# A change to a kernel

A Trainium2 kernel in raw Bass. Each change is traced through the code before it is run; then its result is given, and at the end why.

## The inputs

From the reference program:

~~~python
kernel_name = 'mk_xattn_ffn_d1_seqx_r4_061e3f'
~~~

The reference program's inputs, by name, type and shape:

~~~text
x: float32 [16, 100, 512]
ctx_2048: float32 [16, 361, 512]
itok_BxS_0_1023: int32 [16, 100]
L0_xattn_W_kvc: float32 [512, 128]
L0_xattn_W_dq: float32 [512, 192]
L0_xattn_W_uq: float32 [192, 2048]
L0_xattn_W_qr: float32 [192, 1024]
L0_xattn_W_uk: float32 [128, 2048]
L0_xattn_W_kr: float32 [128, 64]
L0_xattn_W_uv: float32 [128, 2048]
L0_xattn_W_o: float32 [2048, 512]
L0_ffn_gate_w: float32 [1408, 512]
L0_ffn_up_w: float32 [1408, 512]
L0_ffn_down_w: float32 [512, 1408]
L0_ffn_gate_s: float32 [1408]
L0_ffn_up_s: float32 [1408]
L0_ffn_down_s: float32 [512]
~~~

## The kernel

This version passes the check below. Parts that the changes do not touch are left out, as marked.

~~~python
from contextlib import ExitStack
import numpy as np
import concourse.bass as bass
from concourse import mybir
F32 = mybir.dt.float32
F32R = mybir.dt.float32r
I32 = mybir.dt.int32
BF16 = mybir.dt.bfloat16
ALU = mybir.AluOpType
ACT = mybir.ActivationFunctionType
AX = mybir.AxisListType
P = 128
NB, LQ, LK, D = 16, 100, 361, 512
H, HD, R = 16, 128, 64
KVC, QC = 128, 192
LOOKBACK = 8
WIN = LOOKBACK + 1
# ... lines 18 to 21 left out
KC = D // P
TOK = NB * LQ
GQ = 7
GK = GQ * WIN
HALF = P // 2
GR = P
GROUPS = 3
GSTART = (0, 13, 26)
STEP = 40
STEPS = 8
TB = STEP * STEPS
BLOCKS = TOK // TB
BG = STEPS * GROUPS
ALLG = BLOCKS * BG
PERIOD = 5
HH = H // 2
SR = GQ * HH
SK = 2 * SR
LT = 80
NLT = TB // LT
ROW = KVC + R
KT = 3
# ... lines 44 to 55 stand in the diff
    def __call__(self, b, k):
        return b * self.per + k
def build(nc, a):
    with ExitStack() as whole:
        def sb(name, shape, dt=F32, stack=whole):
# ... lines 61 to 67 stand in the diff
        rows = sb("rows", [LT, NLT, D])
        with ExitStack() as plain:
            rowsT32 = sb("rowsT32", [P, KC, TB], F32, plain)
# ... lines 71 to 73 left out
        ln_q = NormStage("lnq", sb, sem, rows, rowsT32, None, ps, ident)
        ln_f = NormStage("lnf", sb, sem, rows, rowsT, four, ps, ident)
# ... lines 76 to 80 left out
        qc_mm = sem("qc_mm")
        ffn = {}
        with ExitStack() as places:
# ... lines 84 to 91 left out
                ffn["raw"] = sb("ffn_raw", [P, IC, WR], F32, plain)
            ffn["lo"] = sb("ffn_lo", [P, IC, WR], F32R, places)
            ffn["hi_front"] = sb("hi_front", [P, FRONT, WR], F32R, places)
            ffn["unread"] = sb("unread", [P, WR], F32, places)
        w = {}
        for name, shape, dt in (
            ("wvo_hi", [P, H, D], F32R), ("wvo_lo", [P, H, D], F32R),
            ("wl_hi", [P, H, P], F32R), ("wl_lo", [P, H, P], F32R), ("wl_2", [P, H, P], F32R),
            ("wr_hi", [P, H, R], F32R), ("wr_lo", [P, H, R], F32R), ("wr_2", [P, H, R], F32R),
# ... lines 101 to 107 stand in the diff
        build_setup(nc, a, w, ps, ident, table, rows, rowsT32, four32, ln_q, qc_mm)
        with ExitStack() as ctx:
            with nc.Block() as block:
                shared = build_attention(nc, block, ctx, a, w, ffn, ps, ident, table, x1, rows, rowsT32, four,
                                         ln_q, ln_f, sums, qc_mm)
                build_ffn(nc, block, ctx, a, ffn, ps, ident, x1, rows, rowsT, four, ln_f, sums, scale, shared,
                          low_mass, low_any, low_flag)
def compress(pe, b, m, w, rowsT, ps, ln, qc_mm):
    pe.wait_ge(ln.hi_ok, Count(NLT)(b, NLT))
    for c in range(KC):
        last = pe.matmul(ps[:, m, 0:TB], w["wdq"][:, c, m * P:(m + 1) * P], rowsT[:, c, :],
                         start=(c == 0), stop=(c == KC - 1))
    last.then_inc(qc_mm, 1)
def build_setup(nc, a, w, ps, ident, table, rows, rowsT, four, ln, qc_mm):
    with ExitStack() as ctx:
        def sb(name, shape, dt=F32, stack=ctx):
            return stack.enter_context(nc.sbuf_tensor(name, shape, dt))
        def sem(name):
            return ctx.enter_context(nc.semaphore(name))
        RAWS = 4
        UQ, UK, UV, QR, WO = 0, 2 * P, 3 * P, 4 * P, 5 * P
        HW = WO + D
        with ExitStack() as plain:
            raw = [sb(f"ctx_raw{i}", [P, KC, TROWS], F32, plain) for i in range(RAWS)]
        lo = [sb(f"ctx_lo{i}", [P, KC, TROWS], F32R) for i in range(RAWS)]
# ... lines 133 to 145 stand in the diff
        part = [sb(f"tab_part{i}", [P, KT, ROW]) for i in range(2)]
        tab = [sb(f"tab{i}", [P, KT, ROW]) for i in range(2)]
        segh = sb("segh", [P, ALLG], I32)
# ... lines 149 to 155 stand in the diff
        sink = sb("sink", [P, KT, R])
        wkv_raw = four[:, :, 0:ROW]
        wkvcT = four[:, :, ROW:ROW + P]
        wkr = sb("wkr", [P, R])
        wkv = sb("wkv", [P, KC, 2 * ROW], F32R)
        hw = [sb(f"head_w{i}", [P, HW]) for i in range(2)]
        w_in, kr_in, seg_in, rk_in, const_in, mask_in = (
            sem(s) for s in ("w_in", "kr_in", "seg_in", "rk_in", "const_in", "mask_in"))
        ctx_in = [sem(f"ctx_in{i}") for i in range(RAWS)]
        hw_in = [sem(f"head_in{i}") for i in range(2)]
        fold, fold_ev, wkv_hi, wkv_lo = (sem(s) for s in ("fold", "fold_ev", "wkv_hi", "wkv_lo"))
        pad, sums, mean, ctx_hi, ctx_lo = (sem(s) for s in ("pad", "sums", "mean", "ctx_hi", "ctx_lo"))
        mm, part_ev, tab_sum, rope_c, rope_s, tab_done = (
            sem(s) for s in ("mm", "part_ev", "tab_sum", "rope_c", "rope_s", "tab_done"))
# ... lines 170 to 176 stand in the diff
                turn(n, 0, n)
            with eng.Fori(1, NB // 4) as q:
                for i in range(4):
                    turn(4 * q + i, q, i)
        with nc.Block() as block:
            @block.sync
            def _(sp):
                def load_ctx(n, i):
                    sp.dma_start(raw[i][:, :, 0:LK], a["ctxT"][bass.ds(n, 1), :, :, :].rearrange("o p c k -> (o p) c k")
                                 ).then_inc(ctx_in[i], 16)
                def load_head(n, i):
                    sp.dma_start(hw[i][:, :], a["head_w"][bass.ds(n, 1), :, :].rearrange("o p c -> (o p) c")
                                 ).then_inc(hw_in[i], 16)
                sp.dma_start(wkvcT, a["wkvcT"].rearrange("p (c k) -> p c k", c=KC)).then_inc(kr_in, 16)
# ... lines 191 to 197 stand in the diff
                load_ctx(1, 1)
                load_head(0, 0)
                sp.dma_start(rows[:, :, :], a["x"][0:TB, :].rearrange("(t p) d -> p t d", p=LT)).then_inc(x_in, 16)
# ... lines 201 to 213 left out
                    sp.wait_ge(r_lo, 2 * n - 2)
                    load_head(n, n % 2)
                sp.wait_ge(const_in, 80)
# ... lines 217 to 222 stand in the diff
                pool.dma_start(w["mask"][:, :], a["mask"]).then_inc(const_in, 16)
                pool.dma_start(w["cosq"][:, :, :], a["cosq"]).then_inc(const_in, 16)
# ... lines 225 to 231 stand in the diff
                    for hf in range(2):
                        pool.tensor_tensor(rc[:, :, 32 * hf:32 * hf + 32], t[:, :, KVC + 32 * hf:KVC + 32 * hf + 32],
                                           cosk[:, :, :], ALU.mult).then_inc(rope_c, 1)
                        pool.tensor_tensor(rs[:, :, 32 * hf:32 * hf + 32],
                                           t[:, :, KVC + 32 - 32 * hf:KVC + 64 - 32 * hf],
                                           sink[:, :, 32 * hf:32 * hf + 32], ALU.mult).then_inc(rope_s, 1)
                    pool.wait_ge(rope_c, 2 * n + 2)
                    pool.wait_ge(rope_s, 2 * n + 2)
                    pool.tensor_tensor(t[:, :, KVC:ROW], rc[:, :, :], rs[:, :, :], ALU.add).then_inc(tab_done, 1)
                    pool.wait_ge(tab_done, n + 1)
                    pool.dma_start(table_rows[bass.ds(n, 1), :, :, :].rearrange("o p t c -> (o p) t c"),
                                   t[:, :, :]).then_inc(tab_out[i % 2], 16)
                    if isinstance(n, int) and n == 0:
                        ln.root(pool, 0)
# ... lines 246 to 256 stand in the diff
                act.wait_ge(fold_ev, 1)
                act.wait_ge(w_in, 16)
                act.activation(wkv[:, :, 0:ROW], wkv_raw[:, :, :], ACT.Copy).then_inc(wkv_hi, 1)
                def high_context(n, q, i):
                    act.wait_ge(ctx_in[i], 16 * (q + 1))
                    if not isinstance(n, int) or n >= 2:
                        act.wait_ge(mm, n - 1)
                    for c in range(KC):
# ... lines 265 to 274 stand in the diff
                    act.activation(part[i % 2][:, :, :], ps[:, b:b + 3, ROW:2 * ROW], ACT.Copy).then_inc(part_ev, 1)
                    act.wait_ge(l_mm, n + 1)
                    for k, name in enumerate(("wl_hi", "wl_2")):
                        act.activation(w[name][:, bass.ds(n, 1), :].rearrange("p o c -> p (o c)"),
                                       ps[:, 6, k * P:(k + 1) * P], ACT.Copy).then_inc(l_hi, 1)
                    act.wait_ge(v_mm, n + 1)
                    act.activation(w["wvo_hi"][:, bass.ds(n, 1), :].rearrange("p o c -> p (o c)"), ps[:, 7, :],
                                   ACT.Copy).then_inc(v_hi, 1)
                    for k, name in enumerate(("wr_hi", "wr_2")):
                        act.activation(w[name][:, bass.ds(n, 1), :].rearrange("p o c -> p (o c)"),
                                       hw[i % 2][:, QR + k * R:QR + (k + 1) * R], ACT.Copy).then_inc(r_hi, 1)
# ... lines 286 to 292 stand in the diff
                turns(act, turn)
                high_weights(NB - 1, NB - 1)
                for t in range(NLT):
                    ln.high(act, 0, t, (0, 1))
            @block.vector
            def _(dve):
                done = [0]
                def link(ins):
                    done[0] += 1
                    ins.then_inc(chain, 1)
                    dve.wait_ge(chain, done[0])
                def key_mask_work():
                    neg = w["neg_all"][:, :].rearrange("p (g j) -> p g j", j=WIN)
                    link(dve.tensor_copy(seghf[:, :], segh[:, :]))
                    link(dve.tensor_tensor(keyh[:, :, :], seghf[:, :].unsqueeze(2).to_broadcast([P, ALLG, WIN]),
                                           joff9[:, :].unsqueeze(1).to_broadcast([P, ALLG, WIN]), ALU.add))
                    link(dve.tensor_scalar(neg, keyh[:, :, :], 0.0, float(LK - 1), ALU.max, ALU.min))
# ... lines 310 to 327 stand in the diff
                                         blocks32[:, :].unsqueeze(1).to_broadcast([P, GROUPS, GK])))
                    dve.memset(done_mark[:, :], 0.0).then_inc(index_ok, 1)
                dve.wait_ge(wkv_hi, 1)
                dve.tensor_tensor(wkv[:, :, ROW:2 * ROW], wkv_raw[:, :, :], wkv[:, :, 0:ROW].bitcast(F32),
                                  ALU.subtract).then_inc(wkv_lo, 1)
                def low_weights(n, q, i):
# ... lines 334 to 337 left out
                    dve.tensor_tensor(tab[i % 2][:, :, :], ps[:, b:b + 3, 0:ROW], part[i % 2][:, :, :],
                                      ALU.add).then_inc(tab_sum, 1)
                    def at(name, rows=slice(0, P)):
                        return w[name][rows, bass.ds(n, 1), :].rearrange("p o c -> p (o c)")
                    dve.wait_ge(l_hi, 2 * n + 2)
                    dve.tensor_tensor(at("wl_lo"), ps[:, 6, 0:P], at("wl_hi").bitcast(F32),
                                      ALU.subtract).then_inc(l_lo, 1)
                    low = slice(R, P)
                    dve.tensor_tensor(at("wl_2", low), ps[low, 6, P:2 * P], at("wl_2", low).bitcast(F32),
                                      ALU.subtract).then_inc(l_lo, 1)
                    dve.wait_ge(v_hi, n + 1)
                    dve.tensor_tensor(at("wvo_lo"), ps[:, 7, :], at("wvo_hi").bitcast(F32),
                                      ALU.subtract).then_inc(v_lo, 1)
                    dve.wait_ge(r_hi, 2 * n + 2)
                    dve.tensor_tensor(at("wr_lo"), hw[i % 2][:, QR:QR + R], at("wr_hi").bitcast(F32),
                                      ALU.subtract).then_inc(r_lo, 1)
                    dve.tensor_tensor(at("wr_2", low), hw[i % 2][low, QR + R:QR + 2 * R],
# ... lines 355 to 362 stand in the diff
                        index_work()
                    if isinstance(n, int):
                        for piece in ((0, 1, 2, 3), (4,), (5,), (6,))[n]:
                            ln.piece(dve, 0, piece, x_in)
# ... lines 367 to 370 left out
            def _(pe):
# ... lines 372 to 377 left out
                def turn(n, q, i):
                    later = not isinstance(n, int)
                    b = 3 * (i % 2)
                    pe.wait_ge(ctx_hi, n + 1)
# ... lines 382 to 390 left out
                    pe.wait_ge(ctx_lo, n + 1)
# ... lines 392 to 408 left out
                pe.wait_ge(tab_sum, NB - 1)
# ... lines 410 to 413 left out
class NormStage:
    def __init__(self, tag, sb, sem, rows, t_hi, t_lo, ps, ident):
        self.rows, self.t_hi, self.t_lo, self.ps, self.ident = rows, t_hi, t_lo, ps, ident
# ... lines 417 to 421 left out
        self.stats_ok, self.power_ok, self.aggr_ok, self.var_ok, self.rstd_ok, self.norm_ok, self.turned, \
            self.hi_ok, self.lo_ok = (
                sem(f"{tag}_{s}") for s in ("stats", "power", "aggr", "var", "rstd", "norm", "turned", "hi", "lo"))
        self.read = self.hi_ok if t_lo is None else self.lo_ok
# ... lines 426 to 428 left out
    def variance(self, dve, b):
# ... lines 430 to 434 left out
        dve.tensor_scalar(self.var[:, :], self.mv[:, :, 1], EPS, None, ALU.add).then_inc(self.var_ok, 1)
# ... lines 436 to 439 left out
    def normalise(self, dve, b, t):
        dve.wait_ge(self.rstd_ok, self.c1(b, 1))
        dve.tensor_scalar(self.rows[:, t, :], self.rows[:, t, :], self.mv[:, t, 0:1],
                          self.rstd[:, t:t + 1], ALU.subtract, ALU.mult).then_inc(self.norm_ok, 1)
# ... lines 444 to 453 left out
    def high(self, act, b, t, banks):
        act.wait_ge(self.turned, self.c4(b, t + 1))
        act.activation(self.t_hi[:, :, t * LT:(t + 1) * LT], self._bank(t, banks), ACT.Copy).then_inc(self.hi_ok, 1)
    def low(self, dve, b, t, banks):
        dve.wait_ge(self.hi_ok, self.c4(b, t + 1))
        cols = slice(t * LT, (t + 1) * LT)
        dve.tensor_tensor(self.t_lo[:, :, cols], self._bank(t, banks), self.t_hi[:, :, cols].bitcast(F32),
                          ALU.subtract).then_inc(self.lo_ok, 1)
    def piece(self, dve, b, n, x_in, loads=1):
        if n == 0:
            dve.wait_ge(x_in, 16 * loads)
# ... lines 465 to 478 left out
class Residual:
    def __init__(self, tag, sem, rows, src, dst):
        self.src, self.dst, self.rows = src, dst, rows
        self.loaded = [sem(f"{tag}_in{i}") for i in range(2)]
        self.summed = sem(f"{tag}_sum")
        self.stored = [sem(f"{tag}_out{i}") for i in range(2)]
    def _tile(self, ap, b, t):
        return ap[bass.ds(b * TB + t * LT, LT), :]
    def load(self, sp, b, t, fresh=False):
# ... lines 488 to 491 left out
    def store(self, sp, b, t):
        sp.wait_ge(self.summed, Count(NLT)(b, t + 1))
        sp.dma_start(self._tile(self.dst, b, t), self.rows[t % 2][:, :]).then_inc(self.stored[t % 2], 16)
    def start(self, sp, b, fresh=False):
# ... lines 496 to 504 left out
    def add(self, dve, b, t, done, bank):
        i = t % 2
        dve.wait_ge(self.loaded[i], b * 32 + 16 * (t // 2) + 16)
        dve.wait_ge(done, Count(NLT)(b, t + 1))
        dve.tensor_tensor(self.rows[i][:, :], bank, self.rows[i][:, :], ALU.add).then_inc(self.summed, 1)
    def finish(self, sp):
        for s in self.stored:
            sp.wait_ge(s, 32 * BLOCKS)
def build_attention(nc, block, ctx, a, w, ffn, ps, ident, table, x1, rows, rowsT, four, ln, ln_f, sums, qc_mm):
    def sb(name, shape, dt=F32, stack=ctx):
        return stack.enter_context(nc.sbuf_tensor(name, shape, dt))
    def sem(name):
        return ctx.enter_context(nc.semaphore(name))
    E = 2 * GROUPS
# ... lines 519 to 524 stand in the diff
    rot = [sb(f"rot{i}", [GR, GROUPS, 2, R]) for i in range(2)]
    rc = sb("rot_c", [GR, GROUPS, R])
    rs = sb("rot_s", [GR, GROUPS, R])
    q_lat = sb("q_lat", [P, 2, TB, HH])
    with ExitStack() as s1:
        pf = [sb(f"prob_wide{i}", [P, E, GK], stack=s1) for i in range(2)]
        pt = [sb(f"probT{i}", [P, GROUPS * SK], stack=s1) for i in range(2)]
    with ExitStack() as s2:
        oT = sb("oT", [P, KC, TB], stack=s2)
    with ExitStack() as s3:
# ... lines 535 to 542 stand in the diff
    sd = [sb(f"score_shift{i}", [P, E, WIN]) for i in range(2)]
    ex = [sb(f"score_exp{i}", [P, E, WIN]) for i in range(2)]
    tot = sb("exp_sum", [P, E])
    inv = sb("exp_inv", [P, E])
    pn = sb("prob", [P, E, WIN])
    res = Residual("res", sem, sums, a["x"], x1)
    x_in, ffn_x_in, tick = sem("x_in"), sem("x1_in"), sem("waited_tick")
    ffn_in = [sem(f"ffn_in{c}") for c in range(IC)]
    whi_ok, wlo_ok = sem("ffn_hi_ok"), sem("ffn_lo_ok")
# ... lines 552 to 557 stand in the diff
        sem(s) for s in ("t_mm", "t_ev", "s_mm", "s_red", "s_scl", "s_max", "s_sub", "s_exp",
                         "s_sum", "s_inv", "s_pn", "pf_ok"))
    p_mm, p_ev, av_mm, lat_ev = (sem(s) for s in ("p_mm", "p_ev", "av_mm", "lat_ev"))
    oh_ok, ol_ok, oh_mm, o_mm, oT_act, oT_dve, bt_mm = (
# ... lines 562 to 568 stand in the diff
    def key_bank(s):
        return 4 if s == 1 else 2
    def q_bank(o):
        return o % 4 if o < 20 else o - 16
    def q_dst(o):
        kind, h = q_out[o]
        return q_lat[:, h % 2, :, h // 2] if kind == "lat" else q_rope[:, :, h]
    def side_tokens(s, side):
# ... lines 577 to 579 left out
        at = side * (GQ - 1)
# ... lines 581 to 591 left out
    def split_high(act, c):
        act.wait_ge(ffn_in[c], 16)
        act.activation(ffn_high(ffn, c), ffn["raw"][:, c, :], ACT.Copy).then_inc(whi_ok, 1)
    def split_low(dve, c):
        dve.wait_ge(whi_ok, c + 1)
        dve.tensor_tensor(ffn["lo"][:, c, :], ffn["raw"][:, c, :], ffn_high(ffn, c).bitcast(F32),
                          ALU.subtract).then_inc(wlo_ok, 1)
    @block.sync
    def _(sp):
        def body(b, first, last):
            sp.wait_ge(ln.turned, c4(b, NLT))
            if not last:
                sp.dma_start(rows[:, :, :], a["x"][bass.ds((b + 1) * TB, TB), :]
                             .rearrange("(t p) d -> p t d", p=LT)).then_inc(x_in, 16)
            else:
                for s in res.stored:
                    sp.wait_ge(s, 32)
                sp.dma_start(rows[:, :, :], x1[0:TB, :].rearrange("(t p) d -> p t d", p=LT)
                             ).then_inc(ffn_x_in, 16)
# ... lines 611 to 639 stand in the diff
            pool.tensor_tensor(rc[:, :, :].rearrange("p g (h r) -> p g h r", h=2),
                              kr.rearrange("p g (h r) -> p g h r", h=2),
                              w["cosq"][:, bass.ds(ph, GROUPS), :].unsqueeze(2)
                              .to_broadcast([GR, GROUPS, 2, R // 2]), ALU.mult).then_inc(rot_cs, 1)
            for hf in range(2):
                pool.tensor_tensor(rs[:, :, 32 * hf:32 * hf + 32], kr[:, :, 32 - 32 * hf:64 - 32 * hf],
                                  w["sinq"][:, bass.ds(ph, GROUPS), 32 * hf:32 * hf + 32],
                                  ALU.mult).then_inc(rot_cs, 1)
            pool.wait_ge(rot_cs, c24(b, 3 * s + 3))
            pool.tensor_tensor(rot[s % 2][:, :, :, :], rc[:, :, :].unsqueeze(2).to_broadcast([GR, GROUPS, 2, R]),
                              rs[:, :, :].unsqueeze(2).to_broadcast([GR, GROUPS, 2, R]), ALU.add).then_inc(rot_ok, 1)
# ... lines 651 to 677 stand in the diff
        for c in range(IC):
            pool.dma_start(ffn["raw"][:, c, :], a["ffn_w"][c]).then_inc(ffn_in[c], 16)
    @block.tensor
    def _(pe):
        def query(b, o):
            kind, h = q_out[o]
# ... lines 684 to 695 left out
        def turn_keys(b, s):
            pe.wait_ge(rot_ok, c8(b, s + 1))
            if s >= 2:
                pe.wait_ge(t_ev, c8(b, 1 if s == 2 else s))
                pe.wait_ge(tr_ev, c8(b, 1 if s == 2 else s))
# ... lines 701 to 714 left out
        def mask_and_rope(b, s):
            pe.wait_ge(tr_ev, c8(b, s + 1))
# ... lines 717 to 727 left out
        def latent(b, s):
            pe.wait_ge(t_ev, c8(b, s + 1))
# ... lines 730 to 737 left out
        def turn_probs(b, s):
            pe.wait_ge(idx_ok, 1)
            pe.wait_ge(pf_ok, c8(b, s + 1))
            if s >= 1:
                pe.wait_ge(p_ev, c16(b, 2 * s))
            for g in range(GROUPS):
                for e in range(2):
                    for side in range(2):
                        lo = side * HALF
                        at = g * SK + e * SR
# ... lines 748 to 750 left out
        def values(b, s):
# ... lines 752 to 759 left out
            last.then_inc(av_mm, 1)
# ... lines 761 to 822 left out
    def _(act):
        def split_compressed(b):
            for m, dst in enumerate((qc_hi, q2_hi)):
                act.wait_ge(qc_mm, c2(b, m + 1))
                act.activation(dst[:, :], ps[:, m, 0:TB], ACT.Copy).then_inc(qc_hi_ok, 1)
        def take_rope_keys(b, s):
            act.wait_ge(tr_mm, c8(b, s + 1))
            if s >= 2:
                act.wait_ge(s_mm, c16(b, 2 * s - 2))
            act.activation(ktr[s % 2][:, :], ps[:, key_bank(s) + 1, 0:GROUPS * GR], ACT.Copy).then_inc(tr_ev, 1)
        def take_latent_keys(b, s):
            act.wait_ge(t_mm, c8(b, s + 1))
            act.activation(ktn[s % 2][:, :], ps[:, key_bank(s), 0:GROUPS * GR], ACT.Copy).then_inc(t_ev, 1)
        def exps(b, s):
            act.wait_ge(s_sub, c8(b, s + 1))
            act.activation(ex[s % 2][:, :, :], sd[s % 2][:, :, :], ACT.Exp).then_inc(s_exp, 1)
        def take_probs(b, s):
            act.wait_ge(p_mm, c8(b, s + 1))
            for side in range(2):
                act.activation(pt[s % 2][side * HALF:side * HALF + GK, :], ps[0:GK, 4 + side, 0:GROUPS * SK],
                               ACT.Copy).then_inc(p_ev, 1)
        def take_values(b, s):
            act.wait_ge(av_mm, c8(b, s + 1))
            for side in range(2):
                if side:
                    act.wait_ge(lat_ev, c16(b, 2 * s + 1))
                act.activation(
                    side_tokens(s, side), ps[:, 6 + side, 0:GROUPS * SK].rearrange("p (g e r) -> p g e r", g=GROUPS, e=2),
                    ACT.Copy).then_inc(lat_ev, 1)
        def high_latent(b, h):
# ... lines 853 to 855 left out
            act.activation(o_hi[h % 2][:, :], q_lat[:, h % 2, :, h // 2], ACT.Copy).then_inc(oh_ok, 1)
        def body(b, first, last):
            if first:
                split_compressed(b)
            for o in range(0, len(q_out), 2):
# ... lines 861 to 864 left out
                act.activation(q_dst(o), ps[:, q_bank(o), 0:TB], ACT.Copy).then_inc(q_act, 1)
# ... lines 866 to 900 left out
            for m in (0, 2):
                act.activation(oT[:, m, :], ps[:, 4 + m, 0:TB], ACT.Copy).then_inc(oT_act, 1)
        blocks_of(act, body)
    @block.vector
    def _(dve):
        def split_compressed(b):
            for m, (hi, lo) in enumerate(((qc_hi, qc_lo), (q2_hi, q2_lo))):
                dve.wait_ge(qc_hi_ok, c2(b, m + 1))
                dve.tensor_tensor(lo[:, :], ps[:, m, 0:TB], hi[:, :].bitcast(F32),
                                  ALU.subtract).then_inc(qc_lo_ok, 1)
        def window(b, s):
# ... lines 912 to 917 left out
            dve.scalar_tensor_tensor(
# ... lines 919 to 922 left out
                op0=ALU.mult, op1=ALU.add).then_inc(s_scl, 1)
            dve.wait_ge(s_scl, c8(b, s + 1))
            dve.tensor_reduce(mx[:, :], sa[:, :, :], AX.X, ALU.max).then_inc(s_max, 1)
            dve.wait_ge(s_max, c8(b, s + 1))
            dve.tensor_tensor(sd[s % 2][:, :, :], sa[:, :, :],
                              mx[:, :].unsqueeze(2).to_broadcast([P, E, WIN]),
                              ALU.subtract).then_inc(s_sub, 1)
        def probs(b, s):
            dve.wait_ge(s_exp, c8(b, s + 1))
            dve.tensor_reduce(tot[:, :], ex[s % 2][:, :, :], AX.X, ALU.add).then_inc(s_sum, 1)
            dve.wait_ge(s_sum, c8(b, s + 1))
            dve.reciprocal(inv[:, :], tot[:, :]).then_inc(s_inv, 1)
            dve.wait_ge(s_inv, c8(b, s + 1))
            dve.tensor_tensor(pn[:, :, :], ex[s % 2][:, :, :],
                              inv[:, :].unsqueeze(2).to_broadcast([P, E, WIN]),
                              ALU.mult).then_inc(s_pn, 1)
            dve.wait_ge(s_pn, c8(b, s + 1))
            if s >= 2:
                dve.wait_ge(p_mm, c8(b, s - 1))
            dve.tensor_tensor(
# ... lines 943 to 945 left out
                .to_broadcast([P, E, GQ, WIN]), ALU.mult).then_inc(pf_ok, 1)
        def low_latent(b, h):
# ... lines 948 to 950 left out
            dve.tensor_tensor(o_lo[h % 2][:, :], q_lat[:, h % 2, :, h // 2], o_hi[h % 2][:, :].bitcast(F32),
                              ALU.subtract).then_inc(ol_ok, 1)
# ... lines 953 to 993 left out
def build_ffn(nc, block, ctx, a, ffn, ps, ident, x1, rows, rowsT, four, ln, sums, scale, attention,
              low_mass, low_any, low_flag):
    def sem(name):
        return ctx.enter_context(nc.semaphore(name))
    w_lo, h_hi, h_lo, act_g, hf, oT = (ffn[s] for s in ("lo", "h_hi", "h_lo", "silu", "hidden", "yT"))
    xT_hi, xT_lo = rowsT, four
    attn_res, attn_turn_back, attn_add_back, x_in, split_high, split_low, wlo_ok = attention
    s_in, tail_in, tail_out = sem("scale_in"), sem("tail_in"), sem("tail_out")
    mass_ok, any_step, any_mm, flag_ok = (sem(s) for s in ("mass_ok", "any_step", "any_mm", "flag_ok"))
    res = Residual("fres", sem, sums, x1, a["out"])
    g_mm, u_mm, silu_ok, hf_ok, hh_ok, hl_ok, d_mm, d_act, d_dve, y_mm = (
        sem(s) for s in ("g_mm", "u_mm", "silu_ok", "hf_ok", "hh_ok", "hl_ok", "d_mm", "d_act", "d_dve", "y_mm"))
    cI, c4, c2 = Count(IC), Count(NLT), Count(2)
    @block.sync
    def _(sp):
        def body(b, first, last):
            if not last:
                sp.wait_ge(ln.turned, c4(b, NLT))
                sp.dma_start(rows[:, :, :], x1[bass.ds((b + 1) * TB, TB), :]
                             .rearrange("(t p) d -> p t d", p=LT)).then_inc(x_in, 16)
# ... lines 1014 to 1024 left out
        sp.wait_ge(ln.turned, NLT * BLOCKS)
# ... lines 1026 to 1029 left out
        for t in range(2, NLT):
            sp.wait_ge(res.summed, NLT * (BLOCKS - 1) + t + 1)
            sp.dma_start(tail[1][t * LT:(t + 1) * LT, :], rows[:, t, :]).then_inc(tail_out, 16)
        for s in res.stored:
            sp.wait_ge(s, 32 * (BLOCKS - 1) + 16)
# ... lines 1035 to 1043 left out
    def _(pe):
# ... lines 1045 to 1060 left out
        def body(b, first, last_block, some_low):
            pe.wait_ge(ln.lo_ok, c4(b, NLT))
            for c in range(IC):
# ... lines 1064 to 1080 left out
                for which, done in ((0, g_mm), (1, u_mm)):
                    product(which, "hi", xT_hi, KC - 1, start=False, stop=True).then_inc(done, 1)
# ... lines 1083 to 1087 left out
            for m in range(KC):
# ... lines 1089 to 1107 left out
                product("hi", h_hi, IC - 1, start=False, stop=True).then_inc(d_mm, 1)
# ... lines 1109 to 1121 left out
    def _(act):
# ... lines 1123 to 1130 left out
        def high(b, c):
            act.wait_ge(hf_ok, cI(b, c + 1))
            act.activation(h_hi[:, c, :], hf[:, c % 2, :], ACT.Copy).then_inc(hh_ok, 1)
# ... lines 1134 to 1165 left out
    def _(dve):
# ... lines 1167 to 1171 left out
        def low(b, c):
            dve.wait_ge(hh_ok, cI(b, c + 1))
            dve.tensor_tensor(h_lo[:, c, :], hf[:, c % 2, :], h_hi[:, c, :].bitcast(F32),
                              ALU.subtract).then_inc(hl_ok, 1)
        def add_back(b, t):
            res.add(dve, b, t, y_mm, ps[0:LT, 6 + t % 2, :])
        def body(b, first, last):
            for c in range(IC):
# ... lines 1180 to 1183 left out
                dve.scalar_tensor_tensor(out=hf[:, c % 2, :], in0=ps[:, 2 + c % 2, 0:TB],
                                         scalar=scale[:, IC + c:IC + c + 1], in1=act_g[:, c % 2, :],
                                         op0=ALU.mult, op1=ALU.mult).then_inc(hf_ok, 1)
# ... lines 1187 to 1199 left out
            for m in range(KC):
# ... lines 1201 to 1204 left out
                if m % 2:
                    dve.wait_ge(d_mm, c4(b, m + 1))
                    dve.tensor_scalar(oT[:, m, :], ps[:, 4 + m % 2, 0:TB],
                                      scale[:, 2 * IC + m:2 * IC + m + 1], None, ALU.mult).then_inc(d_dve, 1)
# ... lines 1209 to 1211 left out
            if last:
# ... lines 1213 to 1215 left out
                for t in range(2, NLT):
                    dve.wait_ge(y_mm, c4(b, t + 1))
                    dve.tensor_tensor(rows[:, t, :], ps[0:LT, 6 + t % 2, :], rows[:, t, :],
                                      ALU.add).then_inc(res.summed, 1)
# ... lines 1220 to 1224 left out
def constants():
    import numpy as np
    f = np.float32
    half = R // 2
    inv_freq = (1.0 / (f(10000.0) ** (np.arange(half, dtype=f) / f(half)))).astype(f)
    ang = np.arange(LK, dtype=f)[:, None] * inv_freq
    cos, sin = np.cos(ang).astype(f), np.sin(ang).astype(f)
    kpos = np.minimum(np.arange(TROWS), LK - 1).reshape(KT, P).T
    first = np.array([s * STEP + g for s in range(TOK // STEP) for g in GSTART])
    side = np.arange(P) // HALF
# ... lines 1235 to 1253 stand in the diff
           L0_xattn_W_uk, L0_xattn_W_kr, L0_xattn_W_uv, L0_xattn_W_o, L0_ffn_gate_w, L0_ffn_up_w,
           L0_ffn_down_w, L0_ffn_gate_s, L0_ffn_up_s, L0_ffn_down_s):
    import numpy as np
    import concourse.bacc as bacc
# ... lines 1258 to 1268 stand in the diff
    arrays["wkr"] = np.asarray(L0_xattn_W_kr)
    arrays["wdq"] = twice(np.asarray(L0_xattn_W_dq).reshape(KC, P, QC).transpose(1, 0, 2))
    uq = twice(np.asarray(L0_xattn_W_uq).reshape(QC, H, HD).transpose(1, 2, 0))
    uk = np.asarray(L0_xattn_W_uk).reshape(KVC, H, HD).transpose(1, 2, 0)
    uv = np.asarray(L0_xattn_W_uv).reshape(KVC, H, HD).transpose(1, 2, 0)
    qr = np.asarray(L0_xattn_W_qr).reshape(QC, H, R).transpose(1, 0, 2)
    arrays["head_w"] = np.concatenate([uq, uk, uv, qr[:, :P], np.concatenate([qr[:, P:], qr[:, P:]], 1),
                                       np.asarray(L0_xattn_W_o).reshape(H, HD, D)], -1)
    gate, up = (np.asarray(m).reshape(IC, P, KC, P).transpose(0, 3, 2, 1).reshape(IC, P, KC * P)
                for m in (L0_ffn_gate_w, L0_ffn_up_w))
# ... lines 1279 to 1285 stand in the diff
        aps[name] = nc.dram_tensor(name + "_dram", arrays[name].shape, mybir.dt.from_np(arrays[name].dtype),
                                   kind="ExternalInput").ap()
    aps["out"] = nc.dram_tensor("out_dram", [TOK, D], F32, kind="ExternalOutput").ap()
    build(nc, aps)
    r = run_bass_kernel_spmd(nc, [{name + "_dram": v for name, v in arrays.items()}], core_ids=[0])
    return r.results[0]["out_dram"].reshape(NB, LQ, D)
~~~

## The check

Each version is built for the chip and then run in the instruction-level simulator with its race detector on. The run must end, and the outputs must be finite and agree with the reference within bounds. A version can fail by a data race, a semaphore race, a deadlock, NaN or inf, wrong values, a read of memory that it has not written, or a refusal by the build. The simulator fills memory that was never written with NaN and refuses most reads of bytes that still belong to an earlier tile. The race detector takes semaphore waits and drains, with what follows from them, as order. Queue order serves between TensorE's matmuls and transposes, except in the row-tile case below; on another engine it does not order a compute instruction's write after an earlier compute instruction's read, whatever the distance. It also counts as data races, when nothing orders them, two engines on one PSUM bank and 32-partition quadrant, reads included; two matmuls from different row tiles of one tiling mode into one bank and quadrant; and two Pool instructions in which different Q7 cores both read or both write the same 16 partitions, the cores being counted from each operand's start partition. A wait on an engine's compute instruction covers its earlier compute instructions. Most reads of SBUF or PSUM bytes last written under another tensor's name are refused, padding included.

## Change 1, to the kernel above

~~~diff
--- before.py
+++ after.py
@@ -44,12 +44,17 @@
 TROWS = KT * P
 SLOTS = STEPS
 FAR = -2.0 ** 127
+MEANS = WIN
+FIRST_ROW = LOOKBACK
+WTOK = 2 * GQ * GROUPS
+WSTEPS = 3
+WROWS = WSTEPS * WTOK
+WSETS = (STEPS + WSTEPS - 1) // WSTEPS
 IC = INTER // P
 WR = 2 * KC * P + D
 FRONT = 7
 EARLY = 3
 AHEAD = 3
-WR = 2 * KC * P + D
 class Count:
     def __init__(self, per):
         self.per = per
@@ -61,7 +66,7 @@
             return stack.enter_context(nc.sbuf_tensor(name, shape, dt))
         def sem(name):
             return whole.enter_context(nc.semaphore(name))
-        table = nc.dram_tensor("kv_table", [NB * TROWS, ROW], F32, kind="Internal").ap()
+        table = nc.dram_tensor("kv_table", [FIRST_ROW + NB * TROWS, ROW], F32, kind="Internal").ap()
         x1 = nc.dram_tensor("x1_rows", [TOK, D], F32, kind="Internal").ap()
         ps = whole.enter_context(nc.psum_tensor("ps", [P, 8, 512], F32))
         ident = sb("ident", [P, P])
@@ -101,7 +106,7 @@
             ("wdq", [P, KC, 2 * P], F32),
             ("mask", [P, GK], F32), ("other", [P, P], BF16), ("blocks", [P, GROUPS * GK], BF16),
             ("cosq", [GR, PERIOD * GROUPS, R // 2], F32),
-            ("sinq", [GR, PERIOD * GROUPS, R], F32), ("idx_all", [GR, ALLG], I32),
+            ("sinq", [GR, PERIOD * GROUPS, R], F32), ("idx_all", [WROWS, BLOCKS * WSETS], I32),
             ("neg_all", [P, ALLG * WIN], F32),
         ):
             w[name] = sb(name, shape, dt)
@@ -133,13 +138,11 @@
         hi = [sb("ctx_hi0", [P, KC, TROWS], F32R)]
         ksum = [sb(f"ctx_sum{i}", [P, KC]) for i in range(2)]
         with ExitStack() as index:
-            segp = sb("segp", [GR, ALLG], I32, index)
-            base = sb("row_base", [GR, ALLG], F32, index)
-            joff = sb("joff", [GR, 1], F32, index)
-            segf = sb("segf", [GR, ALLG], F32, index)
-            key = sb("key", [GR, ALLG], F32, index)
-            empty = sb("empty", [GR, ALLG], F32, index)
-            over = sb("over", [GR, ALLG], F32, index)
+            segw = sb("segw", [WROWS, BLOCKS * WSETS], I32, index)
+            base = sb("row_base", [WROWS, BLOCKS * WSETS], F32, index)
+            segf = sb("segf", [WROWS, BLOCKS * WSETS], F32, index)
+            empty = sb("empty", [WROWS, BLOCKS * WSETS], F32, index)
+            over = sb("over", [WROWS, BLOCKS * WSETS], F32, index)
             other32 = sb("other32", [P, P], F32, index)
             blocks32 = sb("blocks32", [P, GK], F32, index)
         hi.append(sb("ctx_hi1", [P, KC, TROWS], F32R))
@@ -149,7 +152,7 @@
         seghf = sb("seghf", [P, ALLG])
         joff9 = sb("joff9", [P, WIN])
         keyh = sb("keyh", [P, ALLG, WIN])
-        zero = sb("zero", [P, KC, TROWS - LK - 1])
+        zero = sb("zero", [P, KC, TROWS - LK - MEANS])
         rc = sb("rope_cos", [P, KT, R])
         rs = sb("rope_sin", [P, KT, R])
         cosk = sb("cosk", [P, KT, R // 2])
@@ -170,7 +173,7 @@
         tab_out = [sem(f"tab_out{i}") for i in range(2)]
         l_mm, l_hi, l_lo, v_mm, v_hi, v_lo, r_hi, r_lo = (
             sem(s) for s in ("l_mm", "l_hi", "l_lo", "v_mm", "v_hi", "v_lo", "r_hi", "r_lo"))
-        chain, x_in = sem("index_chain"), sem("first_rows_in")
+        chain, x_in, front_in = sem("index_chain"), sem("first_rows_in"), sem("front_rows")
         index_ok, done_mark = sem("index_ok"), sb("done_mark", [1, 1])
         def turns(eng, turn, first=0):
             for n in range(4):
@@ -191,7 +194,7 @@
                 sp.dma_start(wkr[:, :], a["wkr"]).then_inc(kr_in, 16)
                 sp.dma_start(wkv_raw[:, :, 0:KVC], a["wkvc"]).then_inc(w_in, 16)
                 load_ctx(0, 0)
-                for dst, name in ((segp, "segp"), (segh, "segh"), (base, "row_base"), (joff, "joff"), (joff9, "joff9")):
+                for dst, name in ((segw, "segw"), (segh, "segh"), (base, "row_base"), (joff9, "joff9")):
                     sp.dma_start(dst[:, :], a[name]).then_inc(seg_in, 16)
                 sp.dma_start(other32[:, :], a["other"]).then_inc(mask_in, 16)
                 sp.dma_start(blocks32[:, :], a["blocks"]).then_inc(mask_in, 16)
@@ -217,6 +220,9 @@
             @block.gpsimd
             def _(pool):
                 pool.memset(zero[:, :, :], 0.0).then_inc(pad, 1)
+                pool.wait_ge(pad, 1)
+                pool.dma_start(table[0:FIRST_ROW, :].rearrange("r (q c) -> (r q) c", c=FIRST_ROW * ROW // P),
+                               zero[:, 0, 0:FIRST_ROW * ROW // P]).then_inc(front_in, 16)
                 pool.dma_start(cosk[:, :, :], a["cosk"]).then_inc(rk_in, 16)
                 pool.dma_start(sink[:, :, :], a["sink"]).then_inc(rk_in, 16)
                 pool.dma_start(ident[:, :], a["ident"]).then_inc(const_in, 16)
@@ -225,7 +231,7 @@
                 pool.dma_start(w["sinq"][:, :, :], a["sinq"]).then_inc(const_in, 16)
                 pool.dma_start(w["wdq"][:, :, :], a["wdq"]).then_inc(const_in, 16)
                 pool.wait_ge(rk_in, 32)
-                table_rows = table.rearrange("(b t p) c -> b p t c", t=KT, p=P)
+                table_rows = table[FIRST_ROW:, :].rearrange("(b t p) c -> b p t c", t=KT, p=P)
                 def rope(n, q, i):
                     t = tab[i % 2]
                     pool.wait_ge(tab_sum, n + 1)
@@ -246,11 +252,12 @@
                 turns(pool, rope)
                 for i in range(2):
                     pool.wait_ge(tab_out[i], 16 * (NB // 2))
+                pool.wait_ge(front_in, 16)
             @block.scalar
             def _(act):
                 act.wait_ge(pad, 1)
                 for half in (*lo, hi[0]):
-                    act.activation(half[:, :, LK + 1:TROWS], zero[:, :, :], ACT.Copy)
+                    act.activation(half[:, :, LK + MEANS:TROWS], zero[:, :, :], ACT.Copy)
                 act.wait_ge(fold, 1)
                 act.activation(wkv_raw[:, :, KVC:ROW], ps[:, 7, 0:KC * R].rearrange("p (c r) -> p c r", c=KC),
                                ACT.Copy).then_inc(fold_ev, 1)
@@ -265,10 +272,12 @@
                         act.activation(hi[i % 2][:, c, 0:LK], raw[i][:, c, 0:LK], ACT.Copy,
                                        accum_out=ksum[i % 2][:, c:c + 1]).then_inc(sums, 1)
                     act.wait_ge(sums, KC * (n + 1))
-                    act.activation(raw[i][:, :, LK:LK + 1], ksum[i % 2][:, :].rearrange("p (c o) -> p c o", o=1),
+                    act.activation(raw[i][:, :, LK:LK + MEANS],
+                                   ksum[i % 2][:, :].unsqueeze(2).to_broadcast([P, KC, MEANS]),
                                    ACT.Copy, scale=1.0 / LK).then_inc(mean, 1)
                     act.wait_ge(mean, n + 1)
-                    act.activation(hi[i % 2][:, :, LK:LK + 1], raw[i][:, :, LK:LK + 1], ACT.Copy).then_inc(ctx_hi, 1)
+                    act.activation(hi[i % 2][:, :, LK:LK + MEANS], raw[i][:, :, LK:LK + MEANS],
+                                   ACT.Copy).then_inc(ctx_hi, 1)
                 def high_weights(n, i):
                     act.wait_ge(mm, n + 1)
                     b = 3 * (i % 2)
@@ -286,7 +295,7 @@
                 def turn(n, q, i):
                     if isinstance(n, int) and n == 1:
                         act.wait_ge(index_ok, 1)
-                        act.activation(hi[1][:, :, LK + 1:TROWS], zero[:, :, :], ACT.Copy)
+                        act.activation(hi[1][:, :, LK + MEANS:TROWS], zero[:, :, :], ACT.Copy)
                     high_context(n, q, i)
                     if not isinstance(n, int) or n >= 1:
                         high_weights(n - 1, i - 1)
@@ -310,18 +319,16 @@
                     link(dve.tensor_tensor(neg, neg, keyh[:, :, :], ALU.not_equal))
                     link(dve.tensor_scalar(neg, neg, NEG, None, ALU.mult))
                 def index_work():
-                    dve.wait_ge(seg_in, 80)
-                    link(dve.tensor_copy(segf[:, :], segp[:, :]))
-                    link(dve.tensor_scalar(key[:, :], segf[:, :], joff[:, 0:1], 0.0, ALU.add, ALU.max))
-                    link(dve.tensor_scalar(key[:, :], key[:, :], float(LK - 1), None, ALU.min))
+                    dve.wait_ge(seg_in, 64)
+                    link(dve.tensor_copy(segf[:, :], segw[:, :]))
                     link(dve.tensor_scalar(empty[:, :], segf[:, :], 0.0, None, ALU.is_lt))
                     link(dve.tensor_scalar(over[:, :], segf[:, :], float(LK - 1 + LOOKBACK), None, ALU.is_gt))
                     link(dve.tensor_tensor(empty[:, :], empty[:, :], over[:, :], ALU.add))
-                    link(dve.tensor_scalar(over[:, :], key[:, :], -1.0, float(LK), ALU.mult, ALU.add))
+                    link(dve.tensor_scalar(over[:, :], segf[:, :], -1.0, float(LK + LOOKBACK), ALU.mult, ALU.add))
                     link(dve.tensor_tensor(over[:, :], over[:, :], empty[:, :], ALU.mult))
-                    link(dve.tensor_tensor(key[:, :], key[:, :], over[:, :], ALU.add))
-                    link(dve.tensor_tensor(key[:, :], key[:, :], base[:, :], ALU.add))
-                    link(dve.tensor_copy(w["idx_all"][:, :], key[:, :]))
+                    link(dve.tensor_tensor(segf[:, :], segf[:, :], over[:, :], ALU.add))
+                    link(dve.tensor_tensor(segf[:, :], segf[:, :], base[:, :], ALU.add))
+                    link(dve.tensor_copy(w["idx_all"][:, :], segf[:, :]))
                     dve.wait_ge(mask_in, 32)
                     link(dve.tensor_copy(w["other"][:, :], other32[:, :]))
                     link(dve.tensor_copy(w["blocks"][:, :].rearrange("p (g k) -> p g k", g=GROUPS),
@@ -355,8 +362,8 @@
                                       at("wr_2", low).bitcast(F32), ALU.subtract).then_inc(r_lo, 1)
                 def turn(n, q, i):
                     dve.wait_ge(ctx_hi, n + 1)
-                    dve.tensor_tensor(lo[i][:, :, 0:LK + 1], raw[i][:, :, 0:LK + 1], hi[i % 2][:, :, 0:LK + 1].bitcast(F32),
-                                      ALU.subtract).then_inc(ctx_lo, 1)
+                    dve.tensor_tensor(lo[i][:, :, 0:LK + MEANS], raw[i][:, :, 0:LK + MEANS],
+                                      hi[i % 2][:, :, 0:LK + MEANS].bitcast(F32), ALU.subtract).then_inc(ctx_lo, 1)
                     if not isinstance(n, int) or n >= 1:
                         low_weights(n - 1, q, i - 1)
                     if isinstance(n, int) and n == 0:
@@ -519,6 +526,7 @@
     sides = (slice(0, HALF), slice(HALF, P))
     qc_hi, qc_lo, q2_hi, q2_lo = (four[:, i, :] for i in range(4))
     kvg = sb("gathered", [GR, SLOTS, GROUPS, ROW])
+    win = [sb(f"key_rows{i}", [WROWS, WIN * ROW]) for i in range(2)]
     ktn = [sb(f"key_latT{i}", [P, GROUPS * GR]) for i in range(2)]
     ktr = [sb(f"key_ropeT{i}", [P, GROUPS * GR]) for i in range(2)]
     q_rope = sb("q_rope", [P, TB, HH])
@@ -535,8 +543,8 @@
         o_hi = [sb(f"o_hi{i}", [P, TB], F32R, stack=s3) for i in range(2)]
         o_lo = [sb(f"o_lo{i}", [P, TB], F32R, stack=s3) for i in range(2)]
     ctx.enter_context(nc.sbuf_tensor("shared_space", [P, 2 * E * GK + 2 * GROUPS * SK + 32], F32))
-    idx = sb("idx", [GR, BG], I32)
-    waited = sb("waited", [GR, STEPS])
+    idx = sb("idx", [WROWS, WSETS], I32)
+    waited = sb("waited", [WROWS, WSETS])
     sc = sb("score", [P, E, WIN])
     sa = sb("score_scaled", [P, E, WIN])
     mx = sb("score_max", [P, E])
@@ -552,6 +560,8 @@
     qc_hi_ok, qc_lo_ok, q_mm, q_act, q_dve = (
         sem(s) for s in ("qc_hi_ok", "qc_lo_ok", "q_mm", "q_act", "q_dve"))
     idx_ok, rot_cs, rot_ok = (sem(s) for s in ("idx_ok", "rot_cos_sin", "rot_ok"))
+    win_in = [sem(f"key_rows_in{i}") for i in range(WSETS)]
+    lone_in = sem("lone_rows_in")
     gath = [sem(f"gathered{i}") for i in range(SLOTS)]
     tr_mm, tr_ev = sem("tr_mm"), sem("tr_ev")
     t_mm, t_ev, s_mm, s_red, s_scl, s_max, s_sub, s_exp, s_sum, s_inv, s_pn, pf_ok = (
@@ -562,7 +572,9 @@
         sem(s) for s in ("oh_ok", "ol_ok", "oh_mm", "o_mm", "oT_act", "oT_dve", "bt_mm"))
     c1, c2, c4, c8, c16, c12, c24 = (Count(n) for n in (1, 2, NLT, STEPS, 16, 12, 24))
     def gathered(b):
-        return 16 * GROUPS * (b + 1)
+        return 16 * 2 * GROUPS * (b + 1)
+    def rows_in(b):
+        return 16 * (b + 1)
     q_out = [("lat", h) for h in range(H)] + [("rope", h) for h in range(HH)]
     def tiles_at(s):
         return {STEPS - 3: (0, 1), STEPS - 2: (2, 3)}.get(s, ())
@@ -611,29 +623,50 @@
             if not first:
                 res.rest(sp, b - 1)
             res.start(sp, b, fresh=first)
+            if first:
+                for side in range(2):
+                    lone = side * HALF + GK
+                    sp.dma_start(kvg[lone:lone + 1, :, :, :].rearrange("p s g r -> p (s g r)"),
+                                 table[0:SLOTS * GROUPS, :].rearrange("(o q) r -> o (q r)", o=1)).then_inc(lone_in, 16)
+                for s in range(STEPS):
+                    spread(0, s, True)
+            if not last:
+                for s in range(STEPS):
+                    spread(b + 1, s, False)
+        def spread(b, s, first):
+            k = s // WSTEPS
+            if s == 0:
+                sp.wait_ge(win_in[k], rows_in(b))
+            if not first:
+                sp.wait_ge(av_mm, c8(b - 1, s + 1))
+            if s and s % WSTEPS == 0:
+                sp.wait_ge(win_in[k], rows_in(b))
+            for g in range(GROUPS):
+                for side in range(2):
+                    at = (s % WSTEPS) * WTOK + (2 * g + side) * GQ
+                    sp.dma_start(kvg[side * HALF:side * HALF + GK, s, g, :], win[k % 2][at:at + GQ, :]
+                                 ).then_inc(gath[s], 16)
         blocks_of(sp, body)
     @block.gpsimd
     def _(pool):
-        def gather(b, s, first=False):
-            if not first:
-                pool.wait_ge(av_mm, c8(b - 1, s + 1))
-                pool.tensor_tensor(waited[:, s:s + 1], ident[:, 0:1], ident[:, 0:1], ALU.add).then_inc(tick, 1)
-            elif s == 0:
-                pool.tensor_tensor(waited[:, s:s + 1], ident[:, 0:1], ident[:, 0:1], ALU.add).then_inc(tick, 1)
-            for g in range(GROUPS):
-                k = s * GROUPS + g
-                pool.indirect_dma_start(
-                    out=kvg[:, s, g, :], out_offset=None, in_=table,
-                    in_offset=bass.IndirectOffsetOnAxis(ap=idx[:, k:k + 1], axis=0),
-                ).then_inc(gath[s], 16)
+        def gather(b, k):
+            if k == 2:
+                for s in range(WSTEPS):
+                    pool.wait_ge(gath[s], gathered(b))
+            pool.tensor_tensor(waited[:, k:k + 1], ident[0:WROWS, 0:1], ident[0:WROWS, 0:1], ALU.add).then_inc(tick, 1)
+            n = WTOK * min(WSTEPS, STEPS - WSTEPS * k)
+            pool.indirect_dma_start(
+                out=win[k % 2][0:n, :], out_offset=None, in_=table,
+                in_offset=bass.IndirectOffsetOnAxis(ap=idx[0:n, k:k + 1], axis=0),
+            ).then_inc(win_in[k], 16)
         def load_index(b):
-            pool.tensor_copy(idx[:, :], w["idx_all"][:, bass.ds(b * BG, BG)]).then_inc(idx_ok, 1)
+            pool.tensor_copy(idx[:, :], w["idx_all"][:, bass.ds(b * WSETS, WSETS)]).then_inc(idx_ok, 1)
             pool.wait_ge(idx_ok, c1(b, 1))
         def rotate(b, s, first):
             ph = ((b * STEPS + s) % PERIOD) * GROUPS
             kr = kvg[:, s, :, KVC:ROW]
             pool.wait_ge(gath[s], gathered(b))
-            if s >= 2:
+            if s >= 2 or not first:
                 pool.wait_ge(tr_mm, c8(b, s - 1))
             if s >= 1 or not first:
                 pool.wait_ge(rot_ok, c8(b, s))
@@ -651,27 +684,24 @@
         def body(b, first, last):
             if first:
                 load_index(0)
-                gather(0, 0, True)
-                gather(0, 1, True)
+                gather(0, 0)
+                gather(0, 1)
+                pool.wait_ge(lone_in, 32)
                 rotate(0, 0, True)
-                gather(0, 2, True)
                 rotate(0, 1, True)
-                for s in (3, 4):
-                    gather(0, s, True)
-                rotate(0, 2, True)
-                for s in range(3, STEPS):
-                    if s + 2 < STEPS:
-                        gather(0, s + 2, True)
+                gather(0, 2)
+                for s in range(2, STEPS):
                     rotate(0, s, True)
             else:
                 for s in range(STEPS):
                     rotate(b, s, False)
             if not last:
+                pool.wait_ge(tick, Count(WSETS)(b, WSETS))
+                load_index(b + 1)
+                gather(b + 1, 0)
+                gather(b + 1, 1)
                 ln.root(pool, b + 1)
-                pool.wait_ge(tick, Count(STEPS)(b, 1))
-                load_index(b + 1)
-                for s in range(STEPS):
-                    gather(b + 1, s)
+                gather(b + 1, 2)
         blocks_of(pool, body)
         ln_f.root(pool, 0)
         pool.wait_ge(av_mm, BLOCKS * STEPS)
@@ -1235,19 +1265,22 @@
     slot = np.minimum(np.arange(P) % HALF, GK - 1)
     tok = first[None, :] + (side * GQ + slot // WIN)[:, None]
     qpos = tok[:, :PERIOD * GROUPS] % LQ
+    at = np.arange(WROWS)
+    step = np.minimum(WSTEPS * np.arange(WSETS)[None, :] + (at // WTOK)[:, None], STEPS - 1)
+    begin = np.array(GSTART)[at % WTOK // (2 * GQ)] + at % (2 * GQ)
+    wintok = np.concatenate([(b * STEPS + step) * STEP + begin[:, None] for b in range(BLOCKS)], 1)
     row = np.arange(P) % HALF // HH
     rowtok = first[None, :] + (side * GQ + np.minimum(row, GQ - 1))[:, None]
     same = row[:, None] == (np.arange(GK) // WIN)[None, :]
     query = np.arange(P)[:, None] % HALF
     other = (query < GQ) & (query != row[None, :])
     blocks = (query < GQ) & (query == (np.arange(GK) // WIN)[None, :])
-    return tok, rowtok, {
+    return wintok, rowtok, {
         "ident": np.eye(P, dtype=f),
         "mask": same.astype(f), "other": other.astype(f), "blocks": np.where(blocks, f(FAR), f(0)),
         "cosk": cos[kpos], "sink": np.concatenate([-sin[kpos], sin[kpos]], -1),
         "cosq": cos[qpos], "sinq": np.concatenate([sin[qpos], -sin[qpos]], -1),
-        "row_base": (tok // LQ * TROWS).astype(f),
-        "joff": (slot % WIN - LOOKBACK).astype(f)[:, None],
+        "row_base": (wintok // LQ * TROWS).astype(f),
         "joff9": np.broadcast_to((np.arange(WIN) - LOOKBACK).astype(f), (P, WIN)),
     }
 def kernel(x, ctx_2048, itok_BxS_0_1023, L0_xattn_W_kvc, L0_xattn_W_dq, L0_xattn_W_uq, L0_xattn_W_qr,
@@ -1258,11 +1291,11 @@
     from concourse.bass_utils import run_bass_kernel_spmd
     def twice(m):
         return np.concatenate([m, m[..., P:]], -1)
-    tok, rowtok, arrays = constants()
+    wintok, rowtok, arrays = constants()
     seg = np.asarray(itok_BxS_0_1023).reshape(TOK)
     arrays["x"] = np.asarray(x).reshape(TOK, D)
     arrays["ctxT"] = np.asarray(ctx_2048).reshape(NB, LK, KC, P).transpose(0, 3, 2, 1)
-    arrays["segp"] = seg[tok]
+    arrays["segw"] = seg[wintok]
     arrays["segh"] = seg[rowtok]
     arrays["wkvc"] = np.asarray(L0_xattn_W_kvc).reshape(KC, P, KVC).transpose(1, 0, 2)
     arrays["wkvcT"] = np.asarray(L0_xattn_W_kvc).T
@@ -1279,7 +1312,7 @@
     arrays["ffn_w"] = np.concatenate([gate, up, np.asarray(L0_ffn_down_w).T.reshape(IC, P, D)], -1)
     arrays["ffn_scale"] = np.concatenate(
         [np.asarray(m).reshape(-1, P).T for m in (L0_ffn_gate_s, L0_ffn_up_s, L0_ffn_down_s)], -1)
-    nc = bacc.Bacc("TRN2", target_bir_lowering=False, num_devices=1)
+    nc = bacc.Bacc("TRN2", target_bir_lowering=False, num_devices=1, dynamic_dma_scratch_size=4096)
     aps = {}
     for name in arrays:
         arrays[name] = np.ascontiguousarray(arrays[name])
~~~

### Trace

1. Hunks in order.
 - Constants: MEANS=9, FIRST_ROW=8, WTOK=2·7·3=42, WSTEPS=3, WROWS=126, WSETS=3; a duplicate WR line goes.
 - `table` grows by 8 front rows.
 - `idx_all` becomes [126, BLOCKS·3]; TOK=1600, TB=320, BLOCKS=5, so [126,15].
 - Index buffers: `segp`, `joff`, `key` go; `segw`, `base`, `segf`, `empty`, `over` are [126,15].
 - `zero` is [128,4,384-361-9=14]; new semaphore `front_in`.
 - sync: four index loads instead of five on `seg_in`.
 - gpsimd setup: the zero store into table rows 0..7; `table_rows` is offset by 8; a closing wait is added.
 - scalar: pads start at LK+9, and the mean is written 9 times.
 - vector: `index_work` is rewritten, and `lo` covers LK+9 columns.
 - attention: `win` [126, 9·192] twice, `idx` [126,3], `waited` [126,3]; `win_in[3]`, `lone_in`; `gathered` is 96(b+1).
 - sync body: lone rows and `spread`; pool: `gather` by window; `rotate` wait widened; `body` reordered.
 - host: `wintok`, `segw`, `row_base`; scratch size 4096.

2. Front store. `table[0:8,:]` with c = 8·192//128 = 12: "r (q c) -> (r q) c" gives q=16, so [128,12]; the source `zero[:,0,0:12]` is 12 of 14 columns. Shapes match. `pool.wait_ge(pad, 1)` precedes it, and `pool.wait_ge(front_in, 16)` ends the Pool setup, so rows 0..7 exist before the attention block. `table[FIRST_ROW:, :]` has 6144 = 16·3·128 rows. Closed.

3. Table contents. Image n occupies rows 8+384n onward; keys 0..360, then nine means at 361..369, then zeros projected to row 383. Are mean rows rotated? Rope positions `kpos` are min(row,360), so all nine mean rows carry the cosine of position 360, as the single row 361 did before. Equal. Closed.

4. Index arithmetic. For a token with seg s the window is table rows start..start+8. Normal: start = s + 384n, absolute, which is relative row s-8 of image n (front 8). So j=0..8 maps to key s-8+j. The old key clamped s+j-8 to 0..360. For s<8 the new rows below zero fall in the previous image's tail (zeros) or the front rows, so key 0 is not repeated. Do those slots count? `neg = not_equal(clamped, keyh)·NEG` masks them. Finite values therefore get weight zero provided NEG is large. For s above 360, up to 368, slots past 360 read mean rows (relative 361..368), finite and masked. Old values there were also masked.
 Empty: s<0 or s>368. `over = -s + 369`, times empty, added to s: 369 + 384n, relative 361..369, all nine mean rows. Every key was masked there, giving a uniform softmax over means, which is also the old behaviour of nine copies of row 361. Are raw scores plus NEG equal across slots? All nine rows hold identical values, so yes. The `segh` part is untouched. `lt` and `gt` cannot both fire, so the sum is 1 at most. Last index: 369+5760=6129, +8=6137 < 6152. In range.

5. Does the indirect DMA read nine consecutive rows? `in_=table` has row 192 floats, `out=win[k%2][0:n,:]` has 1728 floats per partition. The index axis is 0, so the offset multiplies a row stride of 192 and the transfer per index has the length of the output row. The Trainium skill does not say how a length wider than the indexed row is treated; table rows are contiguous, so the reading runs on. Whether the builder demands equal shapes is not shown. Left as a risk.

6. Spread geometry. `win[at:at+7, :]` is [7,1728]; the destination `kvg[side·64 : side·64+63, s, g, :]` is [63,192]. Both hold 12096 elements; the flattened order is token·9+j, matching slot//9 and slot%9. Destination is a [63,192] pattern with partition in dim 0, source [7,1728]; each steps one partition in dim 0, so no later dimension crosses partitions. A DMA between differing shapes of equal count is not described by the skill; the builder decides. k for the spray must divide 63 and 7: 7 engines, and HWDGE still brings the count to 16. `at` maximum is 2·42+5·7=119, +7=126. Closed.

7. Host mapping. at%42//14 is g and at%14 is side·7+offset, so begin = GSTART[g]+side·7+offset, agreeing with `(2*g+side)*GQ`. `step=min(3k+at//42,7)`: set 2 has n=42·min(3,2)=84 rows, steps 6 and 7. Columns concatenate per block as b·3+k, matching `bass.ds(b*WSETS, WSETS)`. Largest token 39·40+26+13=1599. Closed. The image is chosen per token by `wintok // LQ`, fine.

8. Semaphores for `gath[s]`: six DMAs of 16 = 96 per block; `gathered(b)=96(b+1)`. Could block b+1 increments satisfy a wait for block b? Spread of b+1,s waits `av_mm ≥ 8b+s+1`, i.e. after step s of block b consumed, and rotation b,s waits first. The gather wait for `gath[s]`, s=0..2 at k==2, is at the same block b. Its increments are finished before the next. Closed. `win_in[k]` is 16 per block, one gather each; the next block's gather is far later on Pool, but could it precede SP's `rows_in(b)` wait? gather(b+1,0) is issued after rotate(b,7), which waited gath[7] of b, hence SP passed all b waits. Closed.

9. Slot reuse. win[0] is used by k=0 and k=2. gather(b,2) waits gath[0..2] complete, so the reads of set 0 are done. gather(b+1,0) overwrites win[0], holding set 2: spread of steps 6,7 completed because rotate(b,6), (b,7) waited `gath`. gather(b+1,1) overwrites win[1] (set 1, steps 3..5), also covered. DMA writes follow the Pool waits. The `waited` tensor_tensor is a Pool instruction before the gather; `waited` columns are rewritten per block: Pool write after its own write at [0:126, k]. Each core touches its own partitions, and between them lies `pool.wait_ge(tick, Count(WSETS)(b, WSETS))`, 3(b+1). Closed.
 `idx` is rewritten by load_index(b+1): readers are the gathers of b, complete since gath was waited. Its write is followed by the `idx_ok` wait.

10. Deadlock. Pool first: gathers 0 and 1, `lone_in` 32, rotate 0,1, then gather 2 waiting gath[0..2]. rotate(0,1) needs rot_ok 1, its own. It needs no `tr_mm` at s<2 first. SP issues in body(0): the printed order waits `ln.turned` 4 first, then loads x rows, then `res.rest` is skipped, `res.start(first)`, lone rows, spread(0,·). Does `ln.turned` for block 0 come without Pool attention work? Root 0 is in setup (`ln.root(pool, 0)`) and pieces 0..6 are in setup, with `ln.high` there too, so turned reached 4 in setup. spread(0,0) waits win_in[0]; steps 0..2 need only it; s=3 waits win_in[1]; s=6 waits win_in[2], whose gather needs gath[0..2], already issued. Closed for block 0.
 Then SP goes on: spread(1,0) waits win_in[0] ≥ 32, issued by Pool after rotate(0,7). Meanwhile PE steps of block 0 need nothing from SP? Residual stores and loads are on SP. In body(0), after `res.start(sp,0)` SP enters spread(1,·), ending at av_mm 8 and win_in[2] ≥32. gather(1,2) sits after `ln.root(pool, 1)`.

11. Does `ln.root(pool, 1)` depend on SP? It needs variance of block 1 from DVE, which needs rows from x_in, issued at the top of SP body(0), before the spreads. But its DVE pieces also sit amid block steps of b=0 in left-out lines. The residual `add(b,t)` of block b: `res.rest(sp, b-1)` happens in SP body b; `tiles_at(s)` names tiles at steps 5 and 6. `res.start(b)` loads what it can before SP's spreads. Body(1): waits turned(1) = 8, loads, `res.rest(0)`, `res.start(1)`, then spread(2,·). Can block 1's steps finish without rest(0)? SP reaches rest(0) after spread(1,7), needing av_mm 8 and win_in of block 1; those need rotate(0,·) and DVE pieces. If block 0's step work at DVE in body 0 had waited on res tiles only issued in `rest(0)`, that would hang, but earlier SP did `rest(0)` only after turned(1) likewise, so DVE reached turned(1) without it. What is new is that rest(0) now also waits av_mm 8 and win_in[2] of 32. turned(1) in earlier code lay at some step of block 0 or its end; steps of block 0 need kvg of block 0 alone. av_mm 8 comes from PE's block 0 steps. If PE's or DVE's step 7 of block 0 waited for an add after rest(0), there would be a cycle; the deciding lines are left out, though residual adds of block 0 need o projection following av_mm 8, so adds cannot precede step 7.

12. Last block: SP body(4) has `if not last` false, so no spread; before it, waits `res.stored` 32. Pool body(4) rotates only, on gath filled by spread(4) in body(3). Closed.

13. The rotate wait `tr_mm ≥ c8(b, s-1)`: for b=1,s=0 this is 7, s=1 is 8. `rot[s%2]` at s=0 overwrites step 6's, whose turn is the 7th. Correct. For first, s=0,1 nothing. rc and rs reuse waits rot_ok. Closed.

14. kvg race. spread(b+1,s) writes `kvg[...,s]` after av_mm 8b+s+1. Other readers: turn_keys (PE, earlier than values) and Pool rotate, whose completion PE waited via rot_ok. Covered. Lone partitions 63 and 127: `kvg[lone:lone+1]` gets table rows 0..23, 24·192=4608 elements, against [1,8·3·192]. Written once; rotation reads all 128 partitions, waiting `lone_in` 32 on Pool before rotate(0,0). Do PE reads of partitions 63 and 127 follow? PE `turn_keys` waits rot_ok, which follows Pool's wait. Rows 0..7 are zeros, 8..23 image 0. Finite. Closed.

15. Cross-queue order of DRAM: table stores are awaited by `tab_out` on Pool at the end of the setup block; SP reads later in another Block. The block end orders engines as it did for gathers' neighbours on Pool; block boundaries are the only barrier for SP, and other setup tensors rely on it. Closed.

16. Setup counts. `seg_in` now has four loads, 64; `dve.wait_ge(seg_in, 64)` matches. `link` chains each op. `zero` is read by Pool DMA and ScalarE only. `raw[..., LK:LK+9]` mean is written by ScalarE after `ctx_in`; the reload of raw[i] writes only 0:LK. WAR against DVE `lo` reading raw columns 361..369 of turn n-4: the mean write follows the same waits as column 361 did, with `ctx_lo` presumably behind the reload. `hi[i%2]` is overwritten after `mm ≥ n-1`, but DVE also reads hi's columns; PE waits ctx_lo n+1 before mm, covering. `hi[1]` aliasing uses index_ok before its pad; the index stack now holds smaller buffers, which hi[1] overlays as before, ordered by `index_ok`.

17. Space. `win` adds 2·1728·4=13824 bytes per partition; `idx`, `waited`, `idx_all`, `neg_all` shrink little: idx_all 480 to 60, idx 96 to 12. Scratch 4096 frees 12 KiB = 12288 from the 16 KiB carveout. Net about +1000 bytes in attention; the total cannot be formed. The deliberate scratch figure suggests fit. With 4096 bytes of ring, the largest Pool DMA is 126 or 128 rows, and wdq 128 rows by up to 4 runs; the skill warns of descriptor overflow for complex patterns, but gives no per-DMA count for 4 KiB. `ctxT`-like loads are on SP.

18. DVE memory access `waited` uses `ident[0:126,0:1]`, two SBUF inputs at one quadrant on Pool; legal. ScalarE `ksum.unsqueeze(2).to_broadcast` is a stride-0 read; legal, with free size 36.

19. Weighing. The riskiest new access is the gather into win[0] for set 2, closed by `pool.wait_ge(gath[s], gathered(b))`; the SP queue's blocking waits close through step 10 and 11. What remains is unseen: SBUF total, scratch ring, and the nine-row indirect read. No fault was found, so the forecast is a pass, with build refusal the main alternative.

Verdict before the run: it passes the check (chance of passing: 69 in 100).

### Result

The version passed the check. It also gave the right result on a Trainium2 chip.

## Why change 1 passed

A near version read memory that it had not written, or went out of bounds:

~~~text
RuntimeError: Attempt to read data for sbuf tensor gathered (id: 92) accessed memory that's potentially conflicting with
  - ctx_lo0 (line 129, 
~~~

From that version to this one:

~~~diff
--- before.py
+++ after.py
@@ -562,4 +562,5 @@
     idx_ok, rot_cs, rot_ok = (sem(s) for s in ("idx_ok", "rot_cos_sin", "rot_ok"))
     win_in = [sem(f"key_rows_in{i}") for i in range(WSETS)]
+    lone_in = sem("lone_rows_in")
     gath = [sem(f"gathered{i}") for i in range(SLOTS)]
     tr_mm, tr_ev = sem("tr_mm"), sem("tr_ev")
@@ -624,4 +625,8 @@
             res.start(sp, b, fresh=first)
             if first:
+                for side in range(2):
+                    lone = side * HALF + GK
+                    sp.dma_start(kvg[lone:lone + 1, :, :, :].rearrange("p s g r -> p (s g r)"),
+                                 table[0:SLOTS * GROUPS, :].rearrange("(o q) r -> o (q r)", o=1)).then_inc(lone_in, 16)
                 for s in range(STEPS):
                     spread(0, s, True)
@@ -662,5 +667,5 @@
             kr = kvg[:, s, :, KVC:ROW]
             pool.wait_ge(gath[s], gathered(b))
-            if s >= 2:
+            if s >= 2 or not first:
                 pool.wait_ge(tr_mm, c8(b, s - 1))
             if s >= 1 or not first:
@@ -682,4 +687,5 @@
                 gather(0, 0)
                 gather(0, 1)
+                pool.wait_ge(lone_in, 32)
                 rotate(0, 0, True)
                 rotate(0, 1, True)
~~~

The spreads fill `kvg[side * HALF:side * HALF + GK, s, g, :]`. GK is 7·9 = 63, so they write partitions 0..62 and 64..126. The removed gathers wrote all 128 partitions through `out=kvg[:, s, g, :]`. `rotate` still reads `kr = kvg[:, s, :, KVC:ROW]` on every partition, so 63 and 127 need another writer.

The two lone DMAs supply it: 8·3·192 = 4608 floats per lone partition, the whole slot range, from table rows 0..23. Rows 0..7 are zeroed under `front_in`; later rows come from the table stores. `pool.wait_ge(lone_in, 32)` stands before `rotate(0, 0, True)`. No spread overwrites those partitions afterwards, so one load serves every block.

The near version lacks both the DMAs and the wait. Its message says a read of `gathered` met bytes conflicting with `ctx_lo0`, a setup tensor. The rule, from the check's statement, is that most reads of bytes last written under another tensor's name are refused, padding included. The message, as far as it is printed, names neither instruction nor partition; the first rotation's read of 63 and 127 is the likely one.

The near diff also adds `or not first` to the `tr_mm` wait, which orders the overwrite of `rot[s % 2]`. The message does not concern that line.

The trace in hindsight. The forecast was right. Step 14 decided it: it names the lone partitions, their 4608 elements and the wait before the first rotation. Step 19 nevertheless ranks "the gather into win[0] for set 2" as riskiest; the near run broke at the lone rows.

Step 14's "Rows 0..7 are zeros, 8..23 image 0. Finite" is true; steps 2 and 15 supply that those rows were written. Step 17 is false where it lists `neg_all` among the tensors that shrink: the diff leaves it at `[P, ALLG * WIN]`, and the net of about 1000 bytes holds without it. Step 18 calls the write of `waited` a DVE access; it is a `pool.tensor_tensor`, as the same sentence then says. The other steps hold as far as the printed code shows.

The pass settles, for builder and simulator, step 5's nine-row indirect read, step 6's unequal DMA shapes and step 17's space and scratch. The chip result also covers this run's values. Steps 10, 11 and 16 rested on left-out lines, such as the raw reload's wait.

To carry over. When a full-partition load is replaced by partial ones, list the partitions that later full-width reads still touch, and find for each a write under that tensor's name and a wait before the first read.
